# Vision transformer block: image tokeniser, linear-factor attention, top-2 expert feed-forward

A Trainium2 kernel in raw Bass, and a series of changes to it. Each change is traced through the code, then its result is given.

The tensor engine turns 64 images into tokens by matmuls with constant operators and by transposes. It then runs eight-head attention over 32 image pairs, in groups of four, and a feed-forward with eight experts gated by the two largest logits. The scalar engine does most PSUM copies, the exponentials and the squares; the vector engine does maxima, sums, norms and expert choice; GpSimd scales the attention weights and shares the norms. One PSUM tensor `banks` is cut into eight banks, `ps[0]` to `ps[7]`, which successive stages reuse under names such as `VPB`, `TB`, `OB` and `SIDE`. Each engine runs its own instruction stream, and only counted semaphores order them: a producer increments and a consumer waits for a total. A prologue on each of the four compute queues fills the pipeline before the shared `attention` loop starts.

## The inputs

The reference program's inputs, by name, type and shape:

~~~text
x: float32 [64, 1, 84, 84]
L0_tok_W: float32 [7, 64]
L0_tok_b: float32 [64]
L0_attn_Q: float32 [8, 32, 64]
L0_attn_K: float32 [8, 32, 64]
L0_attn_VO: float32 [8, 64, 64]
L0_ffn_gamma: float32 [64]
L0_ffn_beta: float32 [64]
L0_ffn_Wr: float32 [64, 8]
L0_ffn_br: float32 [8]
L0_ffn_W1: float32 [8, 64, 128]
L0_ffn_b1: float32 [8, 128]
L0_ffn_W2: float32 [8, 128, 64]
L0_ffn_b2: float32 [8, 64]
~~~

## The kernel

This version passes the check below. Parts that the changes do not touch are left out, as marked.

~~~python
import concourse.bass as bass
from concourse import mybir
from contextlib import ExitStack
F32 = mybir.dt.float32
F32R = mybir.dt.float32r
BF16 = mybir.dt.bfloat16
ALU = mybir.AluOpType
ACT = mybir.ActivationFunctionType
AX = mybir.AxisListType
IMGS, PX, T, D = 64, 84, 64, 64
GRID = 8
HEADS, R = 8, 32
EXPERTS, HID = 8, 128
HALVES, PAIRS = 2, 16
NPAIR = HALVES * PAIRS
GP = 4
GCOL = GP * 2 * T
NG = NPAIR // GP
TOK = IMGS * T
MAPS = 7
FROWS = 64
QCOL = 512
NQ = TOK // (2 * QCOL)
EPS = 1e-5
BIG = -3.0e38
MAGIC = 0x5F3759DF
I32 = mybir.dt.int32
X_BANKS = (0, 1, 2, 3, 5, 6, 7, 5)
def vit_block(nc, x, tok_w, tok_b, wq, wk, wvo, gamma, beta, wr, br, w1, b1, w2, b2,
              ops_c, square_c, pick_c, out):
    ctx = ExitStack()
    with ctx:
        def sb(name, shape, dt=F32):
            return ctx.enter_context(nc.sbuf_tensor(name, shape, dt))
        def sem(name):
            return ctx.enter_context(nc.semaphore(name))
        early = sb("early", [128, IMGS * 2 * PX])
# ... lines 38 to 52 left out
        fold_f = square[:, 128:256]
        mask = square[:, 256:256 + GRID]
        rev = square[:, 256 + GRID:256 + 2 * GRID]
        one = square[:, 256 + 2 * GRID:]
        wrep = sb("wrep", [128, D])
        wavg = sb("wavg", [128, 1])
        wtok = sb("wtok", [128, GRID, D])
        wmean = sb("wmean", [128, GRID])
        identb = sb("identb", [128, 128], BF16)
        fold = sb("fold", [128, 128], F32R)
        pick_f = sb("pick_f", [24, EXPERTS, 128])
        pick = sb("pick", [24, EXPERTS, 128], BF16)
        h = sb("h", [128, NQ, 2, 4, D])
        xc = sb("xc", [128, NQ, 2, 4, D])
        sq = sb("sq", [128, NQ, 2, 4, D])
        x12 = sb("x12", [128, 8 * NQ, 2, D])
        xT = sb("xT", [128, TOK], F32R)
        xfT = sb("xfT", [128, TOK], F32R)
        mean = sb("mean", [128, 8 * NQ])
# ... lines 72 to 114 left out
        gp = sb("gp", [128, 16, 3, EXPERTS], BF16)
        gT = sb("gT", [24, TOK], BF16)
        gTs = sb("gTs", [24, 2 * QCOL], BF16)
        banks = ctx.enter_context(nc.psum_tensor("banks", [128, 8, 512], F32))
        ps = [banks[:, b, :] for b in range(8)]
        VPB, TB, OB, SIDE = ps[4], ps[5], ps[6], ps[7]
        YB = ps[6]
        ld_x = [sem(f"ld_x{c}") for c in range(4)]
        ld_row, ld_con, ld_tok, ld_att, ld_ffn, ld_ffp = (sem(n) for n in ("ld_row", "ld_con", "ld_tok", "ld_att", "ld_ffn", "ld_ffp"))
        zeroed, consts, wtok_sb, wprep, bias_mm, bias_sb = (sem(n) for n in ("zeroed", "consts", "wtok_sb", "wprep", "bias_mm", "bias_sb"))
        t0_mm, t0_act, t0_dve, t1_mm, t1_act, t1_dve = (sem(n) for n in ("t0_mm", "t0_act", "t0_dve", "t1_mm", "t1_act", "t1_dve"))
        ft_mm, ft_sb, mean_mm, h_mm, h_sb = (sem(n) for n in ("ft_mm", "ft_sb", "mean_mm", "h_mm", "h_sb"))
        qk_mm, qk_half, qk_sb = sem("qk_mm"), sem("qk_half"), sem("qk_sb")
        dve_step = sem("dve_step")
        centred, squared, normed, part1, part2 = (sem(n) for n in ("centred", "squared", "normed", "part1", "part2"))
        xt_mm, xt_act, xt_dve = sem("xt_mm"), sem("xt_act"), sem("xt_dve")
        x_mm, x_sb, prep_mm, prep_sb = sem("x_mm"), sem("x_sb"), sem("prep_mm"), sem("prep_sb")
        s_mm, mx_done, s_sub, e_done, sm_done, r_done, p_norm = (sem(n) for n in (
            "s_mm", "mx_done", "s_sub", "e_done", "sm_done", "r_done", "p_norm"))
        t_mm, t_sb, v_mm, v_sb, o_mm, o_sb = (sem(n) for n in ("t_mm", "t_sb", "v_mm", "v_sb", "o_mm", "o_sb"))
        side_mm, side_free = sem("side_mm"), sem("side_free")
        join_mm, join_sb, mean_sb, lg_sb, pool_step = (sem(n) for n in ("join_mm", "join_sb", "mean_sb", "lg_sb", "pool_step"))
        rstd_sb, gates_mm, gates_sb = sem("rstd_sb"), sem("gates_mm"), sem("gates_sb")
        lead_v, lead_t, gate_sp = sem("lead_v"), sem("lead_t"), sem("gate_sp")
# ... lines 139 to 141 left out
        def halfs(t, f):
            return t[:, 2 * f:2 * f + 2].rearrange("p k a j e -> p (k a j) e")
        def centre(engine, f):
            c = slice(16 * f, 16 * f + 16)
            return engine.tensor_tensor(halfs(xc, f), halfs(h, f), mean[:, c].unsqueeze(2).to_broadcast([128, 16, D]), ALU.subtract)
        def apply(engine, f):
            c = slice(16 * f, 16 * f + 16)
            return engine.tensor_tensor(halfs(sq, f), halfs(xc, f), rstd[:, c].unsqueeze(2).to_broadcast([128, 16, D]), ALU.mult)
        def second_part(engine, f):
            c = slice(16 * f, 16 * f + 16)
            return engine.tensor_tensor(x12[:, c, 1, :], halfs(sq, f), x12[:, c, 0, :], ALU.subtract)
        def gates(engine, link, f):
# ... lines 154 to 162 left out
            link(engine.tensor_copy(gp[:, :, 1, :], oh2[:, :, :]))
            engine.tensor_tensor(gp[:, :, 2, :], oh2[:, :, :], gp[:, :, 1, :], ALU.subtract).then_inc(gate_sp, 1)
        def attention(slot, side):
            with slot.engine.Fori(0, NG // 4) as i:
                for q in range(2):
                    for p in range(GP):
                        slot(i * 2 + q, q, p, i * (2 * GP) + (q * GP + p), 2)
            for g in range(NG // 2, NG):
                for p in range(GP):
                    slot(g, g % 2, p, g * GP + p, min(2, NG - 1 - g))
                    side(0, (g - NG // 2) * GP + p)
        def feed_forward(step, side, before_loop=lambda: None):
            for k in range(NQ // 2):
                step(k, lambda n: side(1, 8 * k + n))
            before_loop()
            with step.engine.Fori(NQ // 2, NQ) as k:
                step(k, lambda n: None)
        def on(engine):
            def mark(f):
                f.engine = engine
                return f
            return mark
        @block.sync
        def _(sp):
            xv = x.rearrange("b c (r s) w -> r (b c) (s w)", s=2)
            for c in range(4):
                for f in range(HALVES):
                    b = 32 * f + 8 * c
                    sp.dma_start(img[:, b:b + 8, :, :].rearrange("r b s w -> r b (s w)"), xv[:, b:b + 8, :]).then_inc(ld_x[c], 16)
            sp.dma_start(w1_s[0:D, :].rearrange("d (n k) -> d n k", k=HID), w1.rearrange("n d k -> d n k")).then_inc(ld_ffn, 16)
            sp.dma_start(w1_s[D:128, :].rearrange("d (n k) -> d n k", k=HID), w1.rearrange("n d k -> d n k")).then_inc(ld_ffn, 16)
            sp.dma_start(w2_s[:, :, :], w2.rearrange("n k d -> k n d")).then_inc(ld_ffn, 16)
            sp.dma_start(pick_f[:, :, :], pick_c).then_inc(ld_ffn, 16)
            ov = out.rearrange("(f m a) (i q j) e -> f q a m i (j e)", f=HALVES, a=2, i=GRID, q=2)
            for k in range(NQ):
                sp.wait_ge(h_out, k + 1)
                for a in range(2):
                    sp.dma_start(ov[k // 2, k % 2, a], h[:, k, a, :, :].rearrange("p j e -> p (j e)")).then_inc(stored, 16)
            sp.wait_ge(stored, 32 * NQ)
        @block.gpsimd
        def _(pool):
            pool.memset(wrep[:, :], 0.0).then_inc(zeroed, 1)
            pool.wait_ge(zeroed, 1)
            for f in range(HALVES):
                pool.dma_start(wrep[64 * f:64 * f + MAPS * GRID, :], tok_w.unsqueeze(1).to_broadcast([MAPS, GRID, D])).then_inc(ld_tok, 16)
                pool.dma_start(wrep[64 * f + MAPS * GRID:64 * f + MAPS * GRID + 1, :], tok_b.rearrange("(a e) -> a e", a=1)).then_inc(ld_tok, 16)
            for f in range(2):
                c = slice(64 * f, 64 * f + 64)
                pool.dma_start(gam[c, :], gamma.rearrange("(e a) -> e a", a=1)).then_inc(ld_ffp, 16)
                pool.dma_start(bet[c, :], beta.rearrange("(e a) -> e a", a=1)).then_inc(ld_ffp, 16)
                pool.dma_start(wr_s[c, :], wr).then_inc(ld_ffp, 16)
            pool.dma_start(br_s[:, :], br.rearrange("(a e) -> a e", a=1).to_broadcast([128, EXPERTS])).then_inc(ld_ffp, 16)
            for c in range(3):
                pool.dma_start(b2_s[8 * c:8 * c + 8, :], b2).then_inc(ld_ffp, 16)
            with nc.allow_non_contiguous_dma(reason="4 KB of biases, hidden unit on partitions"):
                pool.dma_start(b1_s[:, :], b1.rearrange("n k -> k n")).then_inc(ld_ffp, 16)
            steps = [0]
            def link(ins):
                steps[0] += 1
                ins.then_inc(pool_step, 1)
                pool.wait_ge(pool_step, steps[0])
            pool.wait_ge(ld_ffn, 16 * 4)
            pool.tensor_copy(pick[:, :, :], pick_f[:, :, :]).then_inc(wprep, 1)
            pool.wait_ge(ld_ffp, 16 * 11)
            link(pool.tensor_copy(b2p[:, 0, :], b2_s[:, :]))
            link(pool.tensor_tensor(b2r[:, :], b2_s[:, :], b2p[:, 0, :], ALU.subtract))
            link(pool.tensor_copy(b2p[:, 1, :], b2r[:, :]))
            pool.tensor_tensor(b2p[:, 2, :], b2r[:, :], b2p[:, 1, :], ALU.subtract).then_inc(wprep, 1)
            pool.wait_ge(mean_sb, 1)
            pool.wait_ge(h_sb, 2)
            centre(pool, 1).then_inc(centred, 1)
            def norm(n, b):
                pool.wait_ge(r_done, n + 1)
                pool.tensor_tensor(
                    pn[:, b, :].rearrange("p (q o u) -> p o q u", o=2, u=T),
                    ex[:, b, :].rearrange("p (o q u) -> p o q u", o=2, u=T),
                    rs[:, b, :].rearrange("p (o q) -> p o q", o=2).unsqueeze(3).to_broadcast([128, 2, 4, T]),
                    ALU.mult).then_inc(p_norm, 1)
            norm(0, 0)
            @on(pool)
            def slot(g, gb, p, n, left):
                if p < GP - 1 or left >= 1:
                    norm(n + 1, (p + 1) % 2)
            attention(slot, lambda f, step: None)
            pool.wait_ge(mean_sb, 3)
            centre(pool, 1).then_inc(centred, 1)
            pool.wait_ge(rstd_sb, 1)
            apply(pool, 1).then_inc(normed, 1)
            pool.wait_ge(part1, 4)
            second_part(pool, 1).then_inc(part2, 1)
            gates(pool, link, 1)
        @block.scalar
        def _(act):
            act.dma_start(ops[:, :], ops_c).then_inc(ld_row, 16)
            act.dma_start(square[:, :], square_c).then_inc(ld_con, 16)
            act.dma_start(q_s[:, :, :], wq.rearrange("h r d -> r h d")).then_inc(ld_att, 16)
            for c in range(2):
                act.dma_start(k_s[:, :, c, :], wk.rearrange("h r d -> r h d")).then_inc(ld_att, 16)
            for o in range(2):
                act.dma_start(vo[64 * o:64 * o + 64, :, :], wvo.rearrange("(q o) d e -> o d q e", o=2)[o]).then_inc(ld_att, 16)
            for c in (1, 3):
                act.wait_ge(t0_mm, c + 1)
                act.activation(t0[:, 4 * c:4 * c + 4, :].rearrange("p m w -> p (m w)"), ps[c][:, 0:4 * PX], ACT.Copy).then_inc(t0_act, 1)
            for c in (1, 3):
                act.wait_ge(t1_mm, c + 1)
                act.activation(t1[:, :, 4 * c:4 * c + 4, :].rearrange("w r m i -> w m r i"),
                               ps[4 + c][0:PX, :].rearrange("w (m r i) -> w m r i", m=4, i=GRID), ACT.Copy).then_inc(t1_act, 1)
            act.wait_ge(qk_mm, 1)
            act.activation(qk1[:, :], ps[1][:, :], ACT.Copy, scale=1.0 / 8.0).then_inc(qk_half, 1)
            def residual(f):
                for a in range(2):
                    act.wait_ge(h_mm, 2 * f + a + 1)
                    if f == 0:
                        act.wait_ge(centred, a + 1)
                    act.activation(h[:, 2 * f:2 * f + 2, a, :, :], ps[2 + 2 * f + a][:, :].rearrange("p (q j e) -> p q j e", q=2, e=D),
                                   ACT.Copy).then_inc(h_sb, 1)
            def squares(f, count):
                act.wait_ge(centred, count)
                act.activation(halfs(sq, f), halfs(xc, f), ACT.Square).then_inc(squared, 1)
            def first_part(f, count):
                act.wait_ge(normed, count)
                act.activation(x12[:, 16 * f:16 * f + 16, 0, :].bitcast(F32R), halfs(sq, f), ACT.Copy).then_inc(part1, 1)
            def xt_out(c):
                act.wait_ge(xt_mm, c + 1)
                f, q, a = c // 4, (c // 2) % 2, c % 2
                act.activation(
                    xT[:, :].rearrange("p (f m a j i) -> p f a j m i", f=2, m=PAIRS, a=2, i=GRID)[:, f, a, 4 * q:4 * q + 4],
                    ps[X_BANKS[c]][:, :].rearrange("p (j m i) -> p j m i", j=4, i=GRID), ACT.Copy).then_inc(xt_act, 1)
            squares(0, 2)
            residual(1)
            residual(0)
            squares(1, 3)
            first_part(0, 1)
            xt_out(1)
            xt_out(3)
            def x_twice(g, gb):
                act.wait_ge(x_mm, g + 1)
                act.activation(xd[:, gb, :], SIDE[:, :], ACT.Copy).then_inc(x_sb, 1)
            def prep(k, gb, q, bank=VPB):
                act.wait_ge(prep_mm, k + 1)
                act.activation(gq[:, gb, q, :], bank[:, :], ACT.Copy).then_inc(prep_sb, 1)
            def exps(n, b):
                act.wait_ge(s_sub, n + 1)
                act.activation(ex[:, b, :], sc[:, b, :], ACT.Exp).then_inc(e_done, 1)
            def values(n, b):
                act.wait_ge(v_mm, n + 1)
                act.activation(vv[:, b].rearrange("p a q e -> p (a q e)"), VPB[:, :], ACT.Copy).then_inc(v_sb, 1)
            x_twice(0, 0)
            for k in range(6):
                prep(k, k // 4, k % 4, (VPB, ps[2])[k % 2])
            first_part(1, 2)
            exps(0, 0)
            values(0, 0)
            exps(1, 1)
            xt_out(5)
            xt_out(7)
            @on(act)
            def slot(g, gb, p, n, left):
                act.wait_ge(t_mm, n + 1)
                act.activation(pT[:, p % 2, :], TB[:, :], ACT.Copy).then_inc(t_sb, 1)
                if p == 0 and left >= 1:
                    x_twice(g + 1, 1 - gb)
                if p < GP - 1 or left >= 1:
                    values(n + 1, (p + 1) % 2)
                if p < 2 and left >= 1:
                    prep(n + 6, 1 - gb, p + 2)
                if p >= 2 and left >= 2:
                    prep(n + 6, gb, p - 2)
                if p < 2 or left >= 1:
                    exps(n + 2, p % 2)
                if p == GP - 1:
                    act.wait_ge(o_mm, g + 1)
                    act.activation(
                        oT[:, :].rearrange("p (j c) -> p j c", j=GRID)[:, :, bass.ds(g * (GP * GRID), GP * GRID)].rearrange("p j (m i) -> p j m i", i=GRID),
                        OB[:, 0:GP * T].rearrange("p (m j i) -> p j m i", m=GP, j=GRID), ACT.Copy).then_inc(o_sb, 1)
            def input_out(f, c):
                act.wait_ge(side_mm, 6 * f + 1 + c)
                act.activation(xfT[:, f * 2048 + c * 512:f * 2048 + c * 512 + 512], SIDE[:, :], ACT.Copy).then_inc(side_free, 1)
            def lead_out(f):
                act.wait_ge(lead_v, f + 1)
                act.activation(lead[:, 1, :], lead[:, 0, :], ACT.Tanh, scale=0.5).then_inc(lead_t, 1)
            def gates_out(f):
                act.wait_ge(side_mm, 6 * f + 6)
                act.activation(gT[:, f * 2048:f * 2048 + 1024], SIDE[0:24, :].bitcast(BF16), ACT.Copy).then_inc(side_free, 1)
            def side(f, step):
                if step == (3, 1)[f]:
# ... lines 349 to 358 left out
            def step(k, side):
# ... lines 360 to 365 left out
                act.wait_ge(y_mm, k * 8 + 8)
                act.activation(yT[:, :], YB[:, :], ACT.Copy).then_inc(y_sb, 1)
            gates_out(0)
            feed_forward(step, side, lambda: gates_out(1))
        @block.vector
        def _(dve):
            steps = [0]
            def link(ins):
                steps[0] += 1
                ins.then_inc(dve_step, 1)
                dve.wait_ge(dve_step, steps[0])
            def rsqrt(y, v, half_v, t, first, last):
                if first == 0:
                    dve.tensor_scalar(half_v, v, -0.5, None, ALU.mult)
                    link(dve.tensor_scalar(y.bitcast(I32), v.bitcast(I32), 1, None, ALU.logical_shift_right))
                    link(dve.tensor_scalar(y.bitcast(I32), y.bitcast(I32), -1.0, float(MAGIC), ALU.mult, ALU.add))
                for _ in range(first, last):
                    link(dve.tensor_tensor(t, y, y, ALU.mult))
                    link(dve.tensor_tensor(t, t, half_v, ALU.mult))
                    link(dve.scalar_tensor_tensor(y, t, 1.5, y, op0=ALU.add, op1=ALU.mult))
            def weights(part):
                if part == 0:
                    dve.wait_ge(ld_ffn, 16 * 4)
                    dve.wait_ge(ld_ffp, 16 * 11)
                    link(dve.tensor_scalar(w1a[:, :], w1_s[:, :], gam[:, :], None, ALU.mult))
                    dve.scalar_tensor_tensor(w1b[:, :], w1_s[:, :], gam[:, :], w1a[:, :].bitcast(F32),
                                             op0=ALU.mult, op1=ALU.subtract).then_inc(wprep, 1)
                    link(dve.tensor_scalar(wrab[:, 0:EXPERTS], wr_s[:, :], gam[:, :], None, ALU.mult))
                    dve.scalar_tensor_tensor(wrab[:, EXPERTS:2 * EXPERTS], wr_s[:, :], gam[:, :], wrab[:, 0:EXPERTS].bitcast(F32),
                                             op0=ALU.mult, op1=ALU.subtract).then_inc(wprep, 1)
                if part == 1:
                    dve.wait_ge(bias_mm, 1)
                    dve.tensor_tensor(b1f[:, :], b1_s[:, :], ps[7][:, 128:136], ALU.add).then_inc(bias_sb, 1)
                    dve.tensor_tensor(brf[:, :], br_s[:, :], ps[7][:, 136:144], ALU.add).then_inc(bias_sb, 1)
            dve.wait_ge(ld_con, 16)
            dve.tensor_copy(identb[:, :], ident[:, :]).then_inc(consts, 1)
            dve.tensor_copy(fold[:, :], fold_f[:, :]).then_inc(consts, 1)
            dve.wait_ge(ld_tok, 64)
            link(dve.reduce_sum(wavg[:, :], wrep[:, :], axis=AX.X))
            link(dve.tensor_scalar(wavg[:, :], wavg[:, :], 1.0 / D, None, ALU.mult))
            dve.tensor_scalar(wmean[:, :], mask[:, :], wavg[:, :], None, ALU.mult).then_inc(wtok_sb, 1)
            dve.tensor_tensor(wtok[:, :, :], wrep[:, :].unsqueeze(1).to_broadcast([128, GRID, D]),
                              mask[:, :].unsqueeze(2).to_broadcast([128, GRID, D]), ALU.mult).then_inc(wtok_sb, 1)
            for c in (0, 2):
                dve.wait_ge(t0_mm, c + 1)
                dve.tensor_copy(t0[:, 4 * c:4 * c + 4, :].rearrange("p m w -> p (m w)"), ps[c][:, 0:4 * PX]).then_inc(t0_dve, 1)
            for c in (0, 2):
                dve.wait_ge(t1_mm, c + 1)
                dve.tensor_copy(t1[:, :, 4 * c:4 * c + 4, :].rearrange("w r m i -> w m r i"),
                                ps[4 + c][0:PX, :].rearrange("w (m r i) -> w m r i", m=4, i=GRID)).then_inc(t1_dve, 1)
            weights(0)
            dve.wait_ge(ft_mm, 1)
            dve.tensor_scalar(feat[:, :], ps[0][:, 0:256], one[:, :], None, ALU.add).then_inc(ft_sb, 1)
            dve.wait_ge(qk_half, 1)
            dve.scalar_tensor_tensor(qk2[:, :], ps[1][:, :], 1.0 / 8.0, qk1[:, :].bitcast(F32),
                                     op0=ALU.mult, op1=ALU.subtract).then_inc(qk_sb, 1)
            dve.wait_ge(mean_mm, 1)
            link(dve.tensor_copy(mean[:, :].rearrange("p (f q a j) -> p f q a j", f=2, q=2, a=2)[:, 0],
                                 ps[0][:, 0:16].rearrange("p (a q j) -> p q a j", a=2, q=2)))
            link(dve.tensor_copy(mean[:, :].rearrange("p (f q a j) -> p f q a j", f=2, q=2, a=2)[:, 1],
                                 ps[6][:, 0:16].rearrange("p (a q j) -> p q a j", a=2, q=2)))
            dve.sem_inc(mean_sb, 1)
            for a in range(2):
                    dve.wait_ge(h_mm, a + 1)
                    for q in range(2):
# ... lines 431 to 434 left out
                    ins.then_inc(centred, 1)
            def scale(f, count, one_eps, eps):
                c = slice(16 * f, 16 * f + 16)
                dve.wait_ge(squared, count)
                link(dve.reduce_sum(var[:, c], halfs(sq, f), axis=AX.X))
                link(dve.tensor_scalar(var[:, c], var[:, c], one_eps / D, eps, ALU.mult, ALU.add))
            def newton(f, first=0, last=3):
                c = slice(16 * f, 16 * f + 16)
                rsqrt(rstd[:, c], var[:, c], hvar[:, c], tmp[:, c], first, last)
            def xt_out(c):
                dve.wait_ge(xt_mm, c + 1)
                f, q, a = c // 4, (c // 2) % 2, c % 2
                dve.tensor_copy(
                    xT[:, :].rearrange("p (f m a j i) -> p f a j m i", f=2, m=PAIRS, a=2, i=GRID)[:, f, a, 4 * q:4 * q + 4],
                    ps[X_BANKS[c]][:, :].rearrange("p (j m i) -> p j m i", j=4, i=GRID)).then_inc(xt_dve, 1)
            scale(0, 1, 1.0, EPS)
            newton(0)
            apply(dve, 0).then_inc(normed, 1)
            scale(1, 2, 1.0, EPS)
            dve.wait_ge(part1, 1)
            second_part(dve, 0).then_inc(part2, 1)
            weights(1)
            xt_out(0)
            xt_out(2)
            newton(1)
            apply(dve, 1).then_inc(normed, 1)
            def less_max(n, b):
                dve.wait_ge(s_mm, n + 1)
                raw = banks[:, 2 * b:2 * b + 2, 0:256].rearrange("p o (q u) -> p o q u", u=T)
                peak = mx[:, b, :].rearrange("p (o q) -> p o q", o=2)
                dve.reduce_max(peak, raw, axis=AX.X).then_inc(mx_done, 1)
                dve.wait_ge(mx_done, n + 1)
                dve.tensor_tensor(sc[:, b, :].rearrange("p (o q u) -> p o q u", o=2, u=T), raw,
                                  peak.unsqueeze(3).to_broadcast([128, 2, 4, T]), ALU.subtract).then_inc(s_sub, 1)
            def sums(n, b):
                dve.wait_ge(e_done, n + 1)
                dve.reduce_sum(sm[:, b, :], ex[:, b, :].rearrange("p (h u) -> p h u", u=T), axis=AX.X).then_inc(sm_done, 1)
                dve.wait_ge(sm_done, n + 1)
                dve.reciprocal(rs[:, b, :], sm[:, b, :]).then_inc(r_done, 1)
            less_max(0, 0)
            dve.wait_ge(part1, 2)
            second_part(dve, 1).then_inc(part2, 1)
            sums(0, 0)
            less_max(1, 1)
            xt_out(4)
            xt_out(6)
            @on(dve)
            def slot(g, gb, p, n, left):
                if p < GP - 1 or left >= 1:
                    sums(n + 1, (p + 1) % 2)
                if p < 2 or left >= 1:
                    less_max(n + 2, p % 2)
            def first_largest(src, onehot, top):
                up = lambda ap: ap.unsqueeze(2).to_broadcast([128, 16, EXPERTS])
                link(dve.reduce_max(top[:, :], src[:, :, :], axis=AX.X))
                link(dve.tensor_tensor(onehot[:, :, :], src[:, :, :], up(top[:, :]), ALU.is_equal))
                link(dve.tensor_tensor(ca[:, :, :], onehot[:, :, :], rev[:, :].unsqueeze(1).to_broadcast([128, 16, EXPERTS]), ALU.mult))
                link(dve.reduce_max(at[:, :], ca[:, :, :], axis=AX.X))
                link(dve.tensor_tensor(onehot[:, :, :], ca[:, :, :], up(at[:, :]), ALU.is_equal))
            def join(f, q):
                k = 2 * f + q
                bank = SIDE if f == 0 else ps[4 + q]
                dve.wait_ge(join_mm, k + 1)
                hk = h[:, k].rearrange("p a j e -> p j a e")
                dve.tensor_tensor(hk, hk, bank[:, :].rearrange("p (j a e) -> p j a e", j=4, e=D), ALU.add).then_inc(join_sb, 1)
            def means(f):
                c = slice(16 * f, 16 * f + 16)
                dve.wait_ge(join_sb, 2 * f + 2)
                link(dve.reduce_sum(mean[:, c], halfs(h, f), axis=AX.X))
                dve.tensor_scalar(mean[:, c], mean[:, c], 1.0 / D, None, ALU.mult).then_inc(mean_sb, 1)
            def gates_out(f):
                dve.wait_ge(gates_mm, f + 1)
                dve.tensor_copy(gT[:, f * 2048 + 1024:f * 2048 + 2048], YB[0:24, :].bitcast(BF16)).then_inc(gates_sb, 1)
            def side(f, step):
# ... lines 509 to 512 left out
                if f == 0 and step == 2:
                    dve.wait_ge(mean_sb, 2)
                    centre(dve, f).then_inc(centred, 1)
                if step == (3, 1)[f]:
                    scale(f, 3 + f, 1.0 + EPS, EPS * EPS)
                if f == 0 and step == 4:
                    newton(0)
                if f == 1 and step == 2:
                    newton(1, 0, 1)
                if f == 1 and step == 3:
                    newton(1, 1, 3)
                    dve.sem_inc(rstd_sb, 1)
                if f == 0 and step == 5:
                    apply(dve, f).then_inc(normed, 1)
                if f == 0 and step == 7:
                    dve.wait_ge(part1, 3)
                    second_part(dve, f).then_inc(part2, 1)
                if step == (12, 11)[f]:
                    dve.wait_ge(side_mm, 6 * f + 5)
                    E3 = [128, 16, EXPERTS]
                    two = SIDE[:, 0:256].rearrange("p (s c n) -> p s c n", c=2, n=EXPERTS)
                    link(dve.tensor_tensor(lg[:, :, :], two[:, :, 0, :], brf[:, :].unsqueeze(1).to_broadcast(E3), ALU.add))
                    dve.tensor_tensor(lg[:, :, :], lg[:, :, :], two[:, :, 1, :], ALU.add).then_inc(lg_sb, 1)
                    dve.wait_ge(lg_sb, f + 1)
                    first_largest(lg, oh1, top1)
                if step == (13, 12)[f]:
                    link(dve.scalar_tensor_tensor(lg2[:, :, :], oh1[:, :, :], BIG, lg[:, :, :], op0=ALU.mult, op1=ALU.add))
                    first_largest(lg2, oh2, top2)
                    dve.tensor_tensor(lead[:, 0, :], top1[:, :], top2[:, :], ALU.subtract).then_inc(lead_v, 1)
                if f == 0 and step == 14:
                    gates(dve, link, 0)
            attention(slot, side)
            def result(k, done):
                dve.wait_ge(yt_mm, done)
                hk = h[:, :, :, :, :].rearrange("p k a j e -> p (k a j e)")[:, bass.ds(k * 512, 512)].rearrange(
                    "p (a j e) -> p j a e", a=2, e=D)
                dve.tensor_tensor(hk, hk, ps[7][:, :].rearrange("p (j a e) -> p j a e", j=4, e=D), ALU.add).then_inc(h_out, 1)
# ... lines 550 to 553 left out
            def step(k, side):
# ... lines 555 to 563 left out
                for n in range(EXPERTS):
                    for a in range(2):
# ... lines 566 to 568 left out
                        if n >= 2:
                            dve.wait_ge(y_mm, k * 8 + (n - 1))
                        dve.tensor_tensor(hw[:, b, :], hid[:, b, :], ps[4 + a][:, :], ALU.mult).then_inc(hw_sb, 1)
                    if n == 0 and not (isinstance(k, int) and k == 0):
                        result(k - 1, k)
                    side(n)
            def second_gates():
                gates_out(1)
                dve.wait_ge(side_free, 10)
                dve.wait_ge(gates_sb, 2)
            feed_forward(step, side, second_gates)
            result(NQ - 1, NQ)
        @block.tensor
        def _(pe):
            pe.wait_ge(ld_row, 16)
            for c in range(4):
                pe.wait_ge(ld_x[c], 32)
                for r in range(2):
                    for q in range(4):
                        b = 32 * (q // 2) + 8 * c + q % 2
                        last = pe.matmul(banks[32 * q:32 * q + 32, c, 0:4 * PX], rowop[:, r, :], img[:, b:b + 7:2, r, :],
                                         start=r == 0, stop=r == 1)
                last.then_inc(t0_mm, 1)
            pe.wait_ge(ld_con, 16)
            for c in range(4):
                pe.wait_ge((t0_dve, t0_act)[c % 2], c // 2 + 1)
                for m in range(4):
                    last = pe.transpose(ps[4 + c][0:PX, 128 * m:128 * m + 128], t0[:, 4 * c + m, :], ident[:, :])
                last.then_inc(t1_mm, 1)
            pe.wait_ge(t1_act, 2)
            pe.wait_ge(t1_dve, 2)
            tv = t1[:, :, :, :].rearrange("w (f a r) m i -> w f a r (m i)", f=2, a=2)
            for r in range(4):
                for f in range(HALVES):
                    last = pe.matmul(ps[0][64 * f:64 * f + 64, 0:256], colop[:, r, :], tv[:, f, :, r, :], start=r == 0, stop=r == 3)
            last.then_inc(ft_mm, 1)
            pe.wait_ge(ld_att, 80)
            for hd in range(HEADS):
                last = pe.matmul(ps[1][:, hd * D:(hd + 1) * D], k_s[:, hd, :, :], q_s[:, hd, :], start=True, stop=True)
            last.then_inc(qk_mm, 1)
            pe.wait_ge(ft_sb, 1)
            pe.wait_ge(wtok_sb, 2)
            for m in range(4):
                f, a = m // 2, m % 2
                last = pe.matmul(ps[6 * f][:, 8 * a:8 * a + 8], feat[64 * f:64 * f + 64, 128 * a:128 * a + 128],
                                 wmean[64 * f:64 * f + 64, :], start=True, stop=True)
            last.then_inc(mean_mm, 1)
            for m in range(4):
                f, a = m // 2, m % 2
                pe.matmul(ps[2 + m][:, :], feat[64 * f:64 * f + 64, 128 * a:128 * a + 128],
                          wtok[64 * f:64 * f + 64, :, :].rearrange("k j e -> k (j e)"), start=True, stop=True).then_inc(h_mm, 1)
            pe.wait_ge(ld_ffn, 16 * 4)
            pe.wait_ge(ld_ffp, 16 * 11)
            for n in range(EXPERTS):
                pe.matmul(ps[7][:, 128 + n:129 + n], w1_s[0:D, n * HID:(n + 1) * HID], bet[0:D, :], start=True, stop=True)
            pe.matmul(ps[7][:, 136:144], bet[0:D, :].to_broadcast([D, 128]), wr_s[0:D, :], start=True, stop=True).then_inc(bias_mm, 1)
            def x_turned(c):
                bank = ps[X_BANKS[c]]
                for j in range(4):
                    last = pe.transpose(bank[:, 128 * j:128 * j + 128], x12[:, 4 * c + j, :, :].rearrange("p a e -> p (a e)"), ident[:, :])
                last.then_inc(xt_mm, 1)
            pe.wait_ge(h_sb, 4)
            pe.wait_ge(part2, 1)
            for c in range(4):
                x_turned(c)
            pe.wait_ge(consts, 2)
            pe.wait_ge(qk_sb, 1)
            pe.wait_ge(xt_act, 2)
            pe.wait_ge(xt_dve, 2)
            def x_twice(g):
                pe.matmul(SIDE[:, :], fold[:, :], xT[:, bass.ds(g * GCOL, GCOL)], start=True, stop=True).then_inc(x_mm, 1)
            def prep(g, q, bank=VPB):
                cols = xT[:, bass.ds(g * GCOL, GCOL)]
                w = slice(128 * q, 128 * q + 128)
                pe.matmul(bank[:, :], qk1[:, w], cols, start=True, stop=False)
                pe.matmul(bank[:, :], qk2[:, w], cols, start=False, stop=True).then_inc(prep_mm, 1)
            def scores(n, gb, p, b):
                for o, a in ((0, 0), (1, 1), (1, 0), (0, 1)):
                    t0 = 128 * p + 64 * a
                    last = pe.matmul(banks[64 * a:64 * a + 64, 2 * b + o, 0:256], xd[64 * o:64 * o + 64, gb, t0:t0 + 64],
                                     gq[64 * o:64 * o + 64, gb, :, t0:t0 + 64], start=True, stop=True)
                last.then_inc(s_mm, 1)
            def values(n, gb, p):
                for a in range(2):
                    for o in range(2):
                        t0 = 128 * p + 64 * a
                        last = pe.matmul(VPB[64 * o:64 * o + 64, 256 * a:256 * a + 256], xd[64 * o:64 * o + 64, gb, t0:t0 + 64],
                                         vo[64 * o:64 * o + 64, :, :].rearrange("p q e -> p (q e)"), start=True, stop=True)
                last.then_inc(v_mm, 1)
            pe.wait_ge(bias_sb, 2)
            x_twice(0)
            for k in range(6):
                if k >= 2:
                    pe.wait_ge(prep_sb, k - 1)
                prep(k // 4, k % 4, (VPB, ps[2])[k % 2])
            pe.wait_ge(x_sb, 1)
            scores(0, 0, 0, 0)
            pe.wait_ge(prep_sb, 6)
            scores(1, 0, 1, 1)
            values(0, 0, 0)
            pe.wait_ge(part2, 2)
            for c in range(4, 8):
                if c == 7:
                    pe.wait_ge(xt_dve, 3)
                x_turned(c)
            pe.wait_ge(xt_dve, 4)
            pe.wait_ge(xt_act, 4)
            @on(pe)
            def slot(g, gb, p, n, left):
                total = NPAIR
                if isinstance(n, int):
                    pe.wait_ge(prep_sb, min(n + 6, total))
                else:
                    pe.wait_ge(prep_sb, n + 6)
                if p == 2 and left >= 1:
                    pe.wait_ge(x_sb, g + 2)
                pe.wait_ge(v_sb, n + 1)
                pe.wait_ge(p_norm, n + 1)
                for q in range(4):
                    last = pe.transpose(TB[:, 128 * q:128 * q + 128], pn[:, p % 2, 128 * q:128 * q + 128], ident[:, :])
                last.then_inc(t_mm, 1)
                if p == 0 and left >= 1:
                    if isinstance(n, int) and n > NPAIR // 2:
                        pe.wait_ge(join_sb, 2)
                    x_twice(g + 1)
                if p < GP - 1:
                    values(n + 1, gb, p + 1)
                elif left >= 1:
                    values(n + 1, 1 - gb, 0)
                if p < 2:
                    scores(n + 2, gb, p + 2, p % 2)
                elif left >= 1:
                    scores(n + 2, 1 - gb, p - 2, p % 2)
                if (p < 2 and left >= 1) or left >= 2:
                    pe.wait_ge(v_sb, n + 2)
                    prep(g + 1 if p < 2 else g + 2, (p + 2) % 4)
                pe.wait_ge(t_sb, n + 1)
                for q in range(4):
                    for a in range(2):
                        last = pe.matmul(OB[64 * a:64 * a + 64, T * p:T * p + T], vv[:, p % 2, a, q, :],
                                         pT[:, p % 2, 128 * q + 64 * a:128 * q + 64 * a + 64], start=q == 0, stop=q == 3)
                if p == GP - 1:
                    last.then_inc(o_mm, 1)
# ... lines 712 to 747 left out
            def logits(f):
                if f == 0:
                    pe.wait_ge(wprep, 4)
                pe.wait_ge(side_free, 5 * f + 4)
                for s in range(16):
                    t = f * 2048 + 128 * s
                    last = pe.matmul(SIDE[:, 16 * s:16 * s + 16], xfT[:, t:t + 128], wrab[:, :], start=True, stop=True)
                last.then_inc(side_mm, 1)
            def hidden(k, n):
                for a in range(2):
                    b = 2 * (n % 2) + a
                    if n >= 2:
                        pe.wait_ge(hid_sb, k * 16 + (2 * (n - 2) + a + 1))
                    cols = xfT[:, bass.ds(k * (2 * QCOL) + a * QCOL, QCOL)]
                    pe.matmul(ps[b][:, :], w1a[:, n * HID:(n + 1) * HID], cols, start=True, stop=False)
                    pe.matmul(ps[b][:, :], w1b[:, n * HID:(n + 1) * HID], cols, start=False, stop=True).then_inc(u_mm, 1)
            def side(f, step):
                if f == 0 and step < 2:
# ... lines 766 to 775 left out
            def step(k, side):
                def spread(n):
                    for a in range(2):
                        if n >= 1:
                            pe.wait_ge(hw_sb, k * 16 + (2 * (n - 1) + a + 1))
                        pe.matmul(ps[4 + a][:, :], pick[:, n, :], gTs[:, a * QCOL:(a + 1) * QCOL], start=True, stop=True).then_inc(g_mm, 1)
                first = isinstance(k, int) and k == 0
                if not first:
# ... lines 784 to 808 left out
            def turned(done):
                pe.wait_ge(y_sb, done)
                if isinstance(done, int) and done == 1:
                    pe.wait_ge(side_free, 7)
                for j in range(4):
                    last = pe.transpose(ps[7][:, 128 * j:128 * j + 128], yT[:, 128 * j:128 * j + 128], ident[:, :])
                last.then_inc(yt_mm, 1)
# ... lines 816 to 819 left out
            def second_gates():
                gates_turned(1, 0)
                gates_turned(1, 1)
                pe.wait_ge(side_free, 10)
                pe.wait_ge(gates_sb, 2)
            feed_forward(step, side, second_gates)
            turned(NQ)
def _half_size(n):
    import numpy as np
    lo, hi = np.zeros((n // 2, n)), np.zeros((n // 2, n))
    for i in range(n // 2):
        lo[i, 2 * i] = lo[i, 2 * i + 1] = hi[i, 2 * i] = 0.7071067811865476
        hi[i, 2 * i + 1] = -0.7071067811865476
    return lo, hi
def _resize(n, m):
    import numpy as np
    at = (np.arange(m) + 0.5) * n / m - 0.5
    w = np.maximum(0.0, 1.0 - np.abs(at[:, None] - np.arange(n)[None]) * m / n)
    return w / w.sum(1, keepdims=True)
def _constants():
# ... lines 840 to 853 left out
    rev = np.tile(EXPERTS - np.arange(EXPERTS), (128, 1))
    fold = np.tile(np.eye(D), (2, 2))
    mask, one = np.zeros((2, FROWS, GRID)), np.zeros((2, FROWS, 1))
    mask[:, :MAPS * GRID] = np.tile(np.eye(GRID), (MAPS, 1))
# ... lines 858 to 864 left out
_INS = ['x', 'L0_tok_W', 'L0_tok_b', 'L0_attn_Q', 'L0_attn_K', 'L0_attn_VO', 'L0_ffn_gamma', 'L0_ffn_beta', 'L0_ffn_Wr',
        'L0_ffn_br', 'L0_ffn_W1', 'L0_ffn_b1', 'L0_ffn_W2', 'L0_ffn_b2']
_CONST = ['ops', 'square', 'pick']
def kernel(**inputs):
# ... lines 869 to 875 left out
    for name, a in given:
        arrays[f"in_{name}_dram"] = a
        args.append(nc.dram_tensor(f"in_{name}_dram", a.shape, _mybir.dt.from_np(a.dtype), kind="ExternalInput").ap())
    args.append(nc.dram_tensor("out_dram", (IMGS, T, D), _mybir.dt.float32, kind="ExternalOutput").ap())
# ... lines 880 to 883 left out
~~~

## The check

Each version is built for the chip and then run in the instruction-level simulator with its race detector on. The run must end, and the outputs must be finite and agree with the reference within bounds. A version can fail by a data race (a PSUM bank conflict among them), a semaphore race, a deadlock, NaN or inf, wrong values, a read of memory that it has not written, or a refusal by the build. The simulator fills memory that was never written with NaN and refuses most reads of bytes that still belong to an earlier tile.

## Change 1, to the kernel above

~~~diff
--- before.py
+++ after.py
@@ -25,6 +25,7 @@
 BIG = -3.0e38
 MAGIC = 0x5F3759DF
 I32 = mybir.dt.int32
+BUSY = (0, 0, 0)
 X_BANKS = (0, 1, 2, 3, 5, 6, 7, 5)
 def vit_block(nc, x, tok_w, tok_b, wq, wk, wvo, gamma, beta, wr, br, w1, b1, w2, b2,
               ops_c, square_c, pick_c, out):
@@ -59,6 +60,7 @@
         wtok = sb("wtok", [128, GRID, D])
         wmean = sb("wmean", [128, GRID])
         identb = sb("identb", [128, 128], BF16)
+        busy = sb("busy", [128, 128], BF16)
         fold = sb("fold", [128, 128], F32R)
         pick_f = sb("pick_f", [24, EXPERTS, 128])
         pick = sb("pick", [24, EXPERTS, 128], BF16)
@@ -121,6 +123,7 @@
         YB = ps[6]
         ld_x = [sem(f"ld_x{c}") for c in range(4)]
         ld_row, ld_con, ld_tok, ld_att, ld_ffn, ld_ffp = (sem(n) for n in ("ld_row", "ld_con", "ld_tok", "ld_att", "ld_ffn", "ld_ffp"))
+        busy_sb = sem("busy_sb")
         zeroed, consts, wtok_sb, wprep, bias_mm, bias_sb = (sem(n) for n in ("zeroed", "consts", "wtok_sb", "wprep", "bias_mm", "bias_sb"))
         t0_mm, t0_act, t0_dve, t1_mm, t1_act, t1_dve = (sem(n) for n in ("t0_mm", "t0_act", "t0_dve", "t1_mm", "t1_act", "t1_dve"))
         ft_mm, ft_sb, mean_mm, h_mm, h_sb = (sem(n) for n in ("ft_mm", "ft_sb", "mean_mm", "h_mm", "h_sb"))
@@ -309,13 +312,14 @@
                 act.activation(vv[:, b].rearrange("p a q e -> p (a q e)"), VPB[:, :], ACT.Copy).then_inc(v_sb, 1)
             x_twice(0, 0)
             for k in range(6):
+                if k == 3:
+                    first_part(1, 2)
                 prep(k, k // 4, k % 4, (VPB, ps[2])[k % 2])
-            first_part(1, 2)
             exps(0, 0)
+            xt_out(5)
+            xt_out(7)
             values(0, 0)
             exps(1, 1)
-            xt_out(5)
-            xt_out(7)
             @on(act)
             def slot(g, gb, p, n, left):
                 act.wait_ge(t_mm, n + 1)
@@ -397,6 +401,7 @@
                     dve.wait_ge(bias_mm, 1)
                     dve.tensor_tensor(b1f[:, :], b1_s[:, :], ps[7][:, 128:136], ALU.add).then_inc(bias_sb, 1)
                     dve.tensor_tensor(brf[:, :], br_s[:, :], ps[7][:, 136:144], ALU.add).then_inc(bias_sb, 1)
+            dve.memset(busy[:, :], 1.0).then_inc(busy_sb, 1)
             dve.wait_ge(ld_con, 16)
             dve.tensor_copy(identb[:, :], ident[:, :]).then_inc(consts, 1)
             dve.tensor_copy(fold[:, :], fold_f[:, :]).then_inc(consts, 1)
@@ -413,7 +418,6 @@
                 dve.wait_ge(t1_mm, c + 1)
                 dve.tensor_copy(t1[:, :, 4 * c:4 * c + 4, :].rearrange("w r m i -> w m r i"),
                                 ps[4 + c][0:PX, :].rearrange("w (m r i) -> w m r i", m=4, i=GRID)).then_inc(t1_dve, 1)
-            weights(0)
             dve.wait_ge(ft_mm, 1)
             dve.tensor_scalar(feat[:, :], ps[0][:, 0:256], one[:, :], None, ALU.add).then_inc(ft_sb, 1)
             dve.wait_ge(qk_half, 1)
@@ -471,13 +475,14 @@
                 dve.reduce_sum(sm[:, b, :], ex[:, b, :].rearrange("p (h u) -> p h u", u=T), axis=AX.X).then_inc(sm_done, 1)
                 dve.wait_ge(sm_done, n + 1)
                 dve.reciprocal(rs[:, b, :], sm[:, b, :]).then_inc(r_done, 1)
-            less_max(0, 0)
             dve.wait_ge(part1, 2)
             second_part(dve, 1).then_inc(part2, 1)
+            less_max(0, 0)
             sums(0, 0)
             less_max(1, 1)
             xt_out(4)
             xt_out(6)
+            weights(0)
             @on(dve)
             def slot(g, gb, p, n, left):
                 if p < GP - 1 or left >= 1:
@@ -580,6 +585,11 @@
             result(NQ - 1, NQ)
         @block.tensor
         def _(pe):
+            def keep_busy(count):
+                for _ in range(count):
+                    pe.matmul(ps[7][:, :], busy[:, :], busy[:, :].unsqueeze(1).to_broadcast([128, 4, 128]), start=True, stop=True)
+            pe.wait_ge(busy_sb, 1)
+            keep_busy(BUSY[0])
             pe.wait_ge(ld_row, 16)
             for c in range(4):
                 pe.wait_ge(ld_x[c], 32)
@@ -595,6 +605,7 @@
                 for m in range(4):
                     last = pe.transpose(ps[4 + c][0:PX, 128 * m:128 * m + 128], t0[:, 4 * c + m, :], ident[:, :])
                 last.then_inc(t1_mm, 1)
+            keep_busy(BUSY[1])
             pe.wait_ge(t1_act, 2)
             pe.wait_ge(t1_dve, 2)
             tv = t1[:, :, :, :].rearrange("w (f a r) m i -> w f a r (m i)", f=2, a=2)
@@ -622,6 +633,7 @@
             for n in range(EXPERTS):
                 pe.matmul(ps[7][:, 128 + n:129 + n], w1_s[0:D, n * HID:(n + 1) * HID], bet[0:D, :], start=True, stop=True)
             pe.matmul(ps[7][:, 136:144], bet[0:D, :].to_broadcast([D, 128]), wr_s[0:D, :], start=True, stop=True).then_inc(bias_mm, 1)
+            keep_busy(BUSY[2])
             def x_turned(c):
                 bank = ps[X_BANKS[c]]
                 for j in range(4):
@@ -665,12 +677,12 @@
             scores(0, 0, 0, 0)
             pe.wait_ge(prep_sb, 6)
             scores(1, 0, 1, 1)
-            values(0, 0, 0)
             pe.wait_ge(part2, 2)
             for c in range(4, 8):
                 if c == 7:
                     pe.wait_ge(xt_dve, 3)
                 x_turned(c)
+            values(0, 0, 0)
             pe.wait_ge(xt_dve, 4)
             pe.wait_ge(xt_act, 4)
             @on(pe)
~~~

The change adds `busy`, `busy_sb` and zero-count `keep_busy` calls, moves `weights(0)` to the end of the vector prologue, and reorders `first_part(1, 2)`, `xt_out`, `less_max(0, 0)` and `values(0, 0, 0)` before the attention loop. Two things are to be checked: whether the reordered prologue waits form no cycle across engines, and whether `weights(1)` reads `b1_s` and `br_s` only after their loads.

On the tensor queue `pe.wait_ge(part2, 2)` now follows `scores(1, 0, 1, 1)` and is followed by four `x_turned` calls and then `values(0, 0, 0)`. The second `part2` comes from `second_part(dve, 1)`, which waits for `part1` 2 from `first_part(1, 2)`. Its own wait is for `normed` 2, from `apply(dve, 1)`, which stands earlier on the vector queue; the three `prep` calls before it need `prep_mm` 3, for which the tensor engine needs only `prep_sb` 1 of the later scalar work. `less_max(0, 0)` then needs `s_mm` 1, `exps(0, 0)` needs `s_sub` 1, `sums(0, 0)` needs `e_done` 1, `less_max(1, 1)` needs `s_mm` 2, and `xt_out(4)` needs `xt_mm` 5. This makes `xt_dve` 3, which releases `x_turned(7)`; `xt_mm` 8 releases the scalar `xt_out(7)`, and `v_mm` 1 its `values(0, 0)`. Every wait leads back to earlier work, so no circle forms.

`weights(1)` begins with `dve.wait_ge(bias_mm, 1)`. The tensor engine issues that matmul behind `pe.wait_ge(ld_ffp, 16 * 11)`. GpSimd issues eleven loads on `ld_ffp`: six for `gam`, `bet` and `wr_s`, one for `br_s`, three for `b2_s`, one for `b1_s`. The full 176 means all have landed, so both biases are ready.

Verdict: it passes the check.

Result: the version passed the check.

## Change 2, on top of change 1

~~~diff
--- before.py
+++ after.py
@@ -25,7 +25,7 @@
 BIG = -3.0e38
 MAGIC = 0x5F3759DF
 I32 = mybir.dt.int32
-BUSY = (0, 0, 0)
+BUSY = (3, 10)
 X_BANKS = (0, 1, 2, 3, 5, 6, 7, 5)
 def vit_block(nc, x, tok_w, tok_b, wq, wk, wvo, gamma, beta, wr, br, w1, b1, w2, b2,
               ops_c, square_c, pick_c, out):
@@ -270,8 +270,6 @@
                 act.wait_ge(t1_mm, c + 1)
                 act.activation(t1[:, :, 4 * c:4 * c + 4, :].rearrange("w r m i -> w m r i"),
                                ps[4 + c][0:PX, :].rearrange("w (m r i) -> w m r i", m=4, i=GRID), ACT.Copy).then_inc(t1_act, 1)
-            act.wait_ge(qk_mm, 1)
-            act.activation(qk1[:, :], ps[1][:, :], ACT.Copy, scale=1.0 / 8.0).then_inc(qk_half, 1)
             def residual(f):
                 for a in range(2):
                     act.wait_ge(h_mm, 2 * f + a + 1)
@@ -294,6 +292,8 @@
             squares(0, 2)
             residual(1)
             residual(0)
+            act.wait_ge(qk_mm, 1)
+            act.activation(qk1[:, :], ps[6][:, :], ACT.Copy, scale=1.0 / 8.0).then_inc(qk_half, 1)
             squares(1, 3)
             first_part(0, 1)
             xt_out(1)
@@ -397,7 +397,7 @@
                     link(dve.tensor_scalar(wrab[:, 0:EXPERTS], wr_s[:, :], gam[:, :], None, ALU.mult))
                     dve.scalar_tensor_tensor(wrab[:, EXPERTS:2 * EXPERTS], wr_s[:, :], gam[:, :], wrab[:, 0:EXPERTS].bitcast(F32),
                                              op0=ALU.mult, op1=ALU.subtract).then_inc(wprep, 1)
-                if part == 1:
+                if part == 2:
                     dve.wait_ge(bias_mm, 1)
                     dve.tensor_tensor(b1f[:, :], b1_s[:, :], ps[7][:, 128:136], ALU.add).then_inc(bias_sb, 1)
                     dve.tensor_tensor(brf[:, :], br_s[:, :], ps[7][:, 136:144], ALU.add).then_inc(bias_sb, 1)
@@ -420,9 +420,6 @@
                                 ps[4 + c][0:PX, :].rearrange("w (m r i) -> w m r i", m=4, i=GRID)).then_inc(t1_dve, 1)
             dve.wait_ge(ft_mm, 1)
             dve.tensor_scalar(feat[:, :], ps[0][:, 0:256], one[:, :], None, ALU.add).then_inc(ft_sb, 1)
-            dve.wait_ge(qk_half, 1)
-            dve.scalar_tensor_tensor(qk2[:, :], ps[1][:, :], 1.0 / 8.0, qk1[:, :].bitcast(F32),
-                                     op0=ALU.mult, op1=ALU.subtract).then_inc(qk_sb, 1)
             dve.wait_ge(mean_mm, 1)
             link(dve.tensor_copy(mean[:, :].rearrange("p (f q a j) -> p f q a j", f=2, q=2, a=2)[:, 0],
                                  ps[0][:, 0:16].rearrange("p (a q j) -> p q a j", a=2, q=2)))
@@ -457,9 +454,12 @@
             scale(1, 2, 1.0, EPS)
             dve.wait_ge(part1, 1)
             second_part(dve, 0).then_inc(part2, 1)
-            weights(1)
+            dve.wait_ge(qk_half, 1)
+            dve.scalar_tensor_tensor(qk2[:, :], ps[6][:, :], 1.0 / 8.0, qk1[:, :].bitcast(F32),
+                                     op0=ALU.mult, op1=ALU.subtract).then_inc(qk_sb, 1)
             xt_out(0)
             xt_out(2)
+            weights(2)
             newton(1)
             apply(dve, 1).then_inc(normed, 1)
             def less_max(n, b):
@@ -482,7 +482,6 @@
             less_max(1, 1)
             xt_out(4)
             xt_out(6)
-            weights(0)
             @on(dve)
             def slot(g, gb, p, n, left):
                 if p < GP - 1 or left >= 1:
@@ -532,6 +531,8 @@
                 if f == 0 and step == 7:
                     dve.wait_ge(part1, 3)
                     second_part(dve, f).then_inc(part2, 1)
+                if f == 0 and step in (9, 10):
+                    weights(step - 9)
                 if step == (12, 11)[f]:
                     dve.wait_ge(side_mm, 6 * f + 5)
                     E3 = [128, 16, EXPERTS]
@@ -589,7 +590,6 @@
                 for _ in range(count):
                     pe.matmul(ps[7][:, :], busy[:, :], busy[:, :].unsqueeze(1).to_broadcast([128, 4, 128]), start=True, stop=True)
             pe.wait_ge(busy_sb, 1)
-            keep_busy(BUSY[0])
             pe.wait_ge(ld_row, 16)
             for c in range(4):
                 pe.wait_ge(ld_x[c], 32)
@@ -605,7 +605,6 @@
                 for m in range(4):
                     last = pe.transpose(ps[4 + c][0:PX, 128 * m:128 * m + 128], t0[:, 4 * c + m, :], ident[:, :])
                 last.then_inc(t1_mm, 1)
-            keep_busy(BUSY[1])
             pe.wait_ge(t1_act, 2)
             pe.wait_ge(t1_dve, 2)
             tv = t1[:, :, :, :].rearrange("w (f a r) m i -> w f a r (m i)", f=2, a=2)
@@ -613,10 +612,7 @@
                 for f in range(HALVES):
                     last = pe.matmul(ps[0][64 * f:64 * f + 64, 0:256], colop[:, r, :], tv[:, f, :, r, :], start=r == 0, stop=r == 3)
             last.then_inc(ft_mm, 1)
-            pe.wait_ge(ld_att, 80)
-            for hd in range(HEADS):
-                last = pe.matmul(ps[1][:, hd * D:(hd + 1) * D], k_s[:, hd, :, :], q_s[:, hd, :], start=True, stop=True)
-            last.then_inc(qk_mm, 1)
+            keep_busy(BUSY[0])
             pe.wait_ge(ft_sb, 1)
             pe.wait_ge(wtok_sb, 2)
             for m in range(4):
@@ -628,12 +624,17 @@
                 f, a = m // 2, m % 2
                 pe.matmul(ps[2 + m][:, :], feat[64 * f:64 * f + 64, 128 * a:128 * a + 128],
                           wtok[64 * f:64 * f + 64, :, :].rearrange("k j e -> k (j e)"), start=True, stop=True).then_inc(h_mm, 1)
+            pe.wait_ge(ld_att, 80)
+            pe.wait_ge(mean_sb, 1)
+            for hd in range(HEADS):
+                last = pe.matmul(ps[6][:, hd * D:(hd + 1) * D], k_s[:, hd, :, :], q_s[:, hd, :], start=True, stop=True)
+            last.then_inc(qk_mm, 1)
+            keep_busy(BUSY[1])
             pe.wait_ge(ld_ffn, 16 * 4)
             pe.wait_ge(ld_ffp, 16 * 11)
             for n in range(EXPERTS):
                 pe.matmul(ps[7][:, 128 + n:129 + n], w1_s[0:D, n * HID:(n + 1) * HID], bet[0:D, :], start=True, stop=True)
             pe.matmul(ps[7][:, 136:144], bet[0:D, :].to_broadcast([D, 128]), wr_s[0:D, :], start=True, stop=True).then_inc(bias_mm, 1)
-            keep_busy(BUSY[2])
             def x_turned(c):
                 bank = ps[X_BANKS[c]]
                 for j in range(4):
@@ -677,12 +678,12 @@
             scores(0, 0, 0, 0)
             pe.wait_ge(prep_sb, 6)
             scores(1, 0, 1, 1)
+            values(0, 0, 0)
             pe.wait_ge(part2, 2)
             for c in range(4, 8):
                 if c == 7:
                     pe.wait_ge(xt_dve, 3)
                 x_turned(c)
-            values(0, 0, 0)
             pe.wait_ge(xt_dve, 4)
             pe.wait_ge(xt_act, 4)
             @on(pe)
~~~

The change moves the query-key product from `ps[1]` to `ps[6]` and later in the queues, moves `weights(0)` into `side`, renames the bias part, and gives `keep_busy` nonzero counts. Two things are to be checked: whether every use of `ps[6]` is ordered around the product by `mean_sb` and `qk_sb`, and whether `ps[7]` holds nothing still needed when `keep_busy` writes it.

`ps[6]` holds the transposes of `c` 2 until the vector copy makes `t1_dve` 2, which the tensor engine waits for, and then sixteen columns of means. The vector engine copies `ps[6][:, 0:16]` under `link`, which waits for that copy, and then runs `dve.sem_inc(mean_sb, 1)`. The eight product matmuls stand behind `pe.wait_ge(mean_sb, 1)`. The scalar engine reads the bank after `qk_mm` 1 and raises `qk_half`; the vector engine reads it after `qk_half` 1 and raises `qk_sb`. The next writer is `x_turned(5)`, since `X_BANKS[5]` is 6, behind `pe.wait_ge(qk_sb, 1)`. The product has one writer and two ordered readers.

`ps[7]` holds the transposes of `c` 3 until the scalar copy makes `t1_act` 2. The three matmuls of `keep_busy(BUSY[0])` stand behind `pe.wait_ge(t1_act, 2)`. The ten of `keep_busy(BUSY[1])` precede the bias matmuls on the same queue, and the Trainium skill's TensorE page says matmuls complete in program order. Columns 128 to 143 therefore hold the biases when `bias_mm` releases `weights(2)`, and `x_twice(0)` waits for `bias_sb` 2. `weights(0)`, at step 9, precedes the vector engine's own wait for the logits at step 12.

Verdict: it passes the check.

Result: the version passed the check.

## Change 3, on top of change 1

~~~diff
--- before.py
+++ after.py
@@ -25,7 +25,7 @@
 BIG = -3.0e38
 MAGIC = 0x5F3759DF
 I32 = mybir.dt.int32
-BUSY = (0, 0, 0)
+BUSY = (9, 3, 16)
 X_BANKS = (0, 1, 2, 3, 5, 6, 7, 5)
 def vit_block(nc, x, tok_w, tok_b, wq, wk, wvo, gamma, beta, wr, br, w1, b1, w2, b2,
               ops_c, square_c, pick_c, out):
~~~

The change sets `BUSY` to `(9, 3, 16)`, so that the three `keep_busy` calls issue matmuls into `ps[7]`. Two things are to be checked: whether the scalar engine has copied the transposes in `ps[7]` to `t1` before `keep_busy(BUSY[1])` writes there, and whether `weights(1)` has read the bias columns of `ps[7]` before `keep_busy(BUSY[2])` writes there.

The transposes of `c` 3 go to `ps[4 + c]`, which is `ps[7]`, and the last of them makes `t1_mm` 4. The scalar engine reads `ps[4 + c][0:PX, :]` after that count and only then makes `t1_act` 2. On the tensor queue `keep_busy(BUSY[1])` stands directly after the transposes and before `pe.wait_ge(t1_act, 2)`. Its three matmuls each write `ps[7][:, :]`, 4 × 128 = 512 columns on 128 partitions. The scalar read covers partitions 0 to 83 of the same bank, so three quadrants are shared. `t1_mm` 4 orders the read after the transposes, and no wait orders it against the three matmuls. The Trainium skill's PSUM page requires two engines to be kept apart by bank and quadrant.

`keep_busy(BUSY[2])` holds a second fault: its sixteen matmuls overwrite columns 128 to 143 right after `bias_mm`, while `pe.wait_ge(bias_sb, 2)` comes much later. The tensor engine gets there only after passing the `t1_act` wait, so the unordered `t1` copy of bank 7 is met first, and that is a data race.

Verdict: it fails with a data race.

Result: the version failed with a data race.

~~~text
PsumBankConflict: PSUM bank conflict (core 0): Activation READ(banks) and the earlier PE WRITE(banks) both use PSUM bank 7, partitions 0-31, and nothing orders them: the earlier instruction is PE instruction #60 and engine Activation is only synchronized with PE instructions through #57. Two engines may not access one 2048-byte PSUM bank within the same 32-partition quadrant at the same time, reads included and whether or not their bytes overlap (here partitions 0-127 on PE and 0-83 on Activation): the bank is one single-ported RAM per partition and the hardware does not arbitrate. On trn2 the NEFF runs to completion and NRT reports TRAINIUM_NC_ERROR_TYPE_PSUM_COLLISION (NRT_EXEC_COMPLETED_WITH_ERR, code 1004), a colliding read can return corrupted data and a colliding Activation or DVE write is mostly dropped; measured for every pairing of a PE write, an Activation read or write and a DVE read or write in one block, clean across quadrants and across banks. Order the two with a semaphore wait, or put them on different banks. (neuron-cc's scheduler fences such pairs, in a pass concourse does not run; Tile serializes the accesses to each PSUM bank.)
[cut]
~~~

## Change 4, on top of change 2

~~~diff
--- before.py
+++ after.py
@@ -25,7 +25,7 @@
 BIG = -3.0e38
 MAGIC = 0x5F3759DF
 I32 = mybir.dt.int32
-BUSY = (3, 10)
+BUSY = (0, 0, 0)
 X_BANKS = (0, 1, 2, 3, 5, 6, 7, 5)
 def vit_block(nc, x, tok_w, tok_b, wq, wk, wvo, gamma, beta, wr, br, w1, b1, w2, b2,
               ops_c, square_c, pick_c, out):
@@ -270,6 +270,8 @@
                 act.wait_ge(t1_mm, c + 1)
                 act.activation(t1[:, :, 4 * c:4 * c + 4, :].rearrange("w r m i -> w m r i"),
                                ps[4 + c][0:PX, :].rearrange("w (m r i) -> w m r i", m=4, i=GRID), ACT.Copy).then_inc(t1_act, 1)
+            act.wait_ge(qk_mm, 1)
+            act.activation(qk1[:, :], ps[1][:, :], ACT.Copy, scale=1.0 / 8.0).then_inc(qk_half, 1)
             def residual(f):
                 for a in range(2):
                     act.wait_ge(h_mm, 2 * f + a + 1)
@@ -316,10 +318,10 @@
                     first_part(1, 2)
                 prep(k, k // 4, k % 4, (VPB, ps[2])[k % 2])
             exps(0, 0)
+            values(0, 0)
+            exps(1, 1)
             xt_out(5)
             xt_out(7)
-            values(0, 0)
-            exps(1, 1)
             @on(act)
             def slot(g, gb, p, n, left):
                 act.wait_ge(t_mm, n + 1)
@@ -394,6 +396,7 @@
                     link(dve.tensor_scalar(w1a[:, :], w1_s[:, :], gam[:, :], None, ALU.mult))
                     dve.scalar_tensor_tensor(w1b[:, :], w1_s[:, :], gam[:, :], w1a[:, :].bitcast(F32),
                                              op0=ALU.mult, op1=ALU.subtract).then_inc(wprep, 1)
+                if part == 1:
                     link(dve.tensor_scalar(wrab[:, 0:EXPERTS], wr_s[:, :], gam[:, :], None, ALU.mult))
                     dve.scalar_tensor_tensor(wrab[:, EXPERTS:2 * EXPERTS], wr_s[:, :], gam[:, :], wrab[:, 0:EXPERTS].bitcast(F32),
                                              op0=ALU.mult, op1=ALU.subtract).then_inc(wprep, 1)
~~~

The change adds an earlier scalar copy of `ps[1]` into `qk1` that increments `qk_half`, zeroes `BUSY`, splits `wrab` into `part == 1`, and moves two `xt_out` calls later. Two things are to be checked: whether all of `ps[1]` has been written when the added activation reads it, and whether `qk_half` at 1 means `qk1` holds the `ps[6]` product that `qk2` needs.

The added activation waits for `qk_mm` 1 and reads `ps[1][:, :]`, all 512 columns. In the version it starts from, the matmuls that raise `qk_mm` write `ps[6]`. The only earlier writer of `ps[1]` is the first image stage, `banks[32 * q:32 * q + 32, c, 0:4 * PX]` with `c` 1, which covers 4 × 84 = 336 columns. The means go to banks 0 and 6, the `h_mm` products to banks 2 to 5, and `keep_busy` now issues nothing. `x_turned(1)` would fill the bank, but it waits for `h_sb` 4, and both `residual` calls stand behind the added activation. So 176 columns have never been written when the scalar engine reads them.

`qk_half` 1 now comes from this first activation, so that count alone no longer means that `qk1` holds the `ps[6]` product. The vector engine reaches that wait later, behind `part1` 1. On a chip the read would return leftover data, which the second activation replaces in `qk1`; the check's rule on unwritten memory is broken all the same, at `ps[1]`.

Verdict: it reads memory that it has not written, or goes out of bounds.

Result: the version read memory that it had not written, or went out of bounds.

~~~text
RuntimeError: Attempt to read data for psum tensor banks (id: 1) accessed memory that's partially uninitialized
~~~
